# Filler matrix products on TensorE around the first group's x transposes during setup

A Trainium2 kernel in raw Bass, reviewed for correctness before it was run.

## The reference

~~~python
import numpy as np
import jax
import jax.numpy as jnp
def _softmax(x, axis=-1):
    return jax.nn.softmax(x, axis=axis)
def _gelu(x):
    return jax.nn.gelu(x, approximate=True)
def _silu(x):
    return jax.nn.silu(x)
def _sigmoid(x):
    return jax.nn.sigmoid(x)
def _layernorm(x, axis=-1, eps=1e-05):
    m = jnp.mean(x, axis=axis, keepdims=True)
    v = jnp.var(x, axis=axis, keepdims=True)
    return (x - m) / jnp.sqrt(v + eps)
def _scatter_add(tgt, idx, src, axis=0):
    return tgt.at[idx].add(src)
def _segment_sum(src, seg, n):
    return jax.ops.segment_sum(src, seg, n)
kernel_name = 'mk_prb_d1_jaxref_r8_35386a'
def setup_inputs(seed: int=0):
    np.random.seed(seed)
    _w = jnp.asarray
    def _L0_attn_setup():
        import jax, jax.numpy as jnp
        import numpy as np
        B, T, V = (4, 512, 128)
        NB = 64
        C = 32
        key = jax.random.key(seed)
        ks = jax.random.split(key, 8)
        return {'x': jax.random.normal(ks[0], (B, T, V), dtype=jnp.float32), 'basis': jax.random.normal(ks[1], (V, 2 * NB), dtype=jnp.float32), 'q_coeffs': jax.random.normal(ks[2], (C, 2 * NB), dtype=jnp.float32) * 0.02, 'k_coeffs': jax.random.normal(ks[3], (C, 2 * NB), dtype=jnp.float32) * 0.02, 'v_coeffs': jax.random.normal(ks[4], (C, 2 * NB), dtype=jnp.float32) * 0.02, 'o_coeffs': jax.random.normal(ks[5], (C, 2 * NB), dtype=jnp.float32) * 0.02, 'decay_logit': jnp.float32(3.0), 'out_scale': jnp.float32(0.1)}
    _L0_attn_in = _L0_attn_setup()
    def _L0_ffn_setup():
        import jax, jax.numpy as jnp
        import numpy as np
        B, S, H, I, E, K = (4, 256, 128, 512, 4, 2)
        def _layer_norm(h, g, b, eps=1e-05):
            mu = h.mean(-1, keepdims=True)
            var = ((h - mu) ** 2).mean(-1, keepdims=True)
            return (h - mu) * jax.lax.rsqrt(var + eps) * g + b
        key = jax.random.key(seed)
        ks = jax.random.split(key, 24)
        rn = lambda k, shape, s=0.02: jax.random.normal(k, shape, dtype=jnp.float32) * s
        z = lambda shape: jnp.zeros(shape, jnp.float32)
        o = lambda shape: jnp.ones(shape, jnp.float32)
        return {'x': rn(ks[0], (B, S, H), 1.0), 'router_w': rn(ks[1], (H, E)), 'router_b': z((E,)), 'load_balancer': o((E,)), 'sw_w1': rn(ks[2], (H, I)), 'sw_w3': rn(ks[3], (H, I)), 'sw_w2': rn(ks[4], (I, H)), 'me_eq_w': rn(ks[5], (H, H)), 'me_eq_b': z((H,)), 'me_wv': rn(ks[6], (H, H)), 'me_bv': z((H,)), 'me_wo': rn(ks[7], (H, H)), 'me_bo': z((H,)), 'me_c1w': rn(ks[8], (H, 2 * H)), 'me_c1b': z((2 * H,)), 'me_c2w': rn(ks[9], (2 * H, H)), 'me_c2b': z((H,)), 'ce_syn_w': rn(ks[10], (H, H)), 'ce_syn_b': z((H,)), 'ce_wv': rn(ks[11], (H, H)), 'ce_bv': z((H,)), 'ce_wo': rn(ks[12], (H, H)), 'ce_bo': z((H,)), 'ce_n1g': o((H,)), 'ce_n1b': z((H,)), 'ce_f1w': rn(ks[13], (H, 2 * H)), 'ce_f1b': z((2 * H,)), 'ce_f2w': rn(ks[14], (2 * H, H)), 'ce_f2b': z((H,)), 'ce_n2g': o((H,)), 'ce_n2b': z((H,)), 'ce_gen_w': rn(ks[15], (H, H)), 'ce_gen_b': z((H,)), 'ml_w1': rn(ks[16], (H, I)), 'ml_b1': z((I,)), 'ml_w2': rn(ks[17], (I, H)), 'ml_b2': z((H,))}
    _L0_ffn_in = _L0_ffn_setup()
    _d = {'L0_attn_x': _L0_attn_in['x'], 'L0_attn_basis': _L0_attn_in['basis'], 'L0_attn_q_coeffs': _L0_attn_in['q_coeffs'], 'L0_attn_k_coeffs': _L0_attn_in['k_coeffs'], 'L0_attn_v_coeffs': _L0_attn_in['v_coeffs'], 'L0_attn_o_coeffs': _L0_attn_in['o_coeffs'], 'L0_attn_decay_logit': _L0_attn_in['decay_logit'], 'L0_attn_out_scale': _L0_attn_in['out_scale'], 'L0_ffn_router_w': _L0_ffn_in['router_w'], 'L0_ffn_router_b': _L0_ffn_in['router_b'], 'L0_ffn_load_balancer': _L0_ffn_in['load_balancer'], 'L0_ffn_sw_w1': _L0_ffn_in['sw_w1'], 'L0_ffn_sw_w3': _L0_ffn_in['sw_w3'], 'L0_ffn_sw_w2': _L0_ffn_in['sw_w2'], 'L0_ffn_me_eq_w': _L0_ffn_in['me_eq_w'], 'L0_ffn_me_eq_b': _L0_ffn_in['me_eq_b'], 'L0_ffn_me_wv': _L0_ffn_in['me_wv'], 'L0_ffn_me_bv': _L0_ffn_in['me_bv'], 'L0_ffn_me_wo': _L0_ffn_in['me_wo'], 'L0_ffn_me_bo': _L0_ffn_in['me_bo'], 'L0_ffn_me_c1w': _L0_ffn_in['me_c1w'], 'L0_ffn_me_c1b': _L0_ffn_in['me_c1b'], 'L0_ffn_me_c2w': _L0_ffn_in['me_c2w'], 'L0_ffn_me_c2b': _L0_ffn_in['me_c2b'], 'L0_ffn_ce_syn_w': _L0_ffn_in['ce_syn_w'], 'L0_ffn_ce_syn_b': _L0_ffn_in['ce_syn_b'], 'L0_ffn_ce_wv': _L0_ffn_in['ce_wv'], 'L0_ffn_ce_bv': _L0_ffn_in['ce_bv'], 'L0_ffn_ce_wo': _L0_ffn_in['ce_wo'], 'L0_ffn_ce_bo': _L0_ffn_in['ce_bo'], 'L0_ffn_ce_n1g': _L0_ffn_in['ce_n1g'], 'L0_ffn_ce_n1b': _L0_ffn_in['ce_n1b'], 'L0_ffn_ce_f1w': _L0_ffn_in['ce_f1w'], 'L0_ffn_ce_f1b': _L0_ffn_in['ce_f1b'], 'L0_ffn_ce_f2w': _L0_ffn_in['ce_f2w'], 'L0_ffn_ce_f2b': _L0_ffn_in['ce_f2b'], 'L0_ffn_ce_n2g': _L0_ffn_in['ce_n2g'], 'L0_ffn_ce_n2b': _L0_ffn_in['ce_n2b'], 'L0_ffn_ce_gen_w': _L0_ffn_in['ce_gen_w'], 'L0_ffn_ce_gen_b': _L0_ffn_in['ce_gen_b'], 'L0_ffn_ml_w1': _L0_ffn_in['ml_w1'], 'L0_ffn_ml_b1': _L0_ffn_in['ml_b1'], 'L0_ffn_ml_w2': _L0_ffn_in['ml_w2'], 'L0_ffn_ml_b2': _L0_ffn_in['ml_b2']}
    _x0 = _d['L0_attn_x']
    _d['L0_attn_x'] = jax.random.normal(jax.random.fold_in(jax.random.key(seed), 1), (16, 512, 128), dtype=_x0.dtype)
    del _x0
    return _d
def reference(L0_attn_x, L0_attn_basis, L0_attn_q_coeffs, L0_attn_k_coeffs, L0_attn_v_coeffs, L0_attn_o_coeffs, L0_attn_decay_logit, L0_attn_out_scale, L0_ffn_router_w, L0_ffn_router_b, L0_ffn_load_balancer, L0_ffn_sw_w1, L0_ffn_sw_w3, L0_ffn_sw_w2, L0_ffn_me_eq_w, L0_ffn_me_eq_b, L0_ffn_me_wv, L0_ffn_me_bv, L0_ffn_me_wo, L0_ffn_me_bo, L0_ffn_me_c1w, L0_ffn_me_c1b, L0_ffn_me_c2w, L0_ffn_me_c2b, L0_ffn_ce_syn_w, L0_ffn_ce_syn_b, L0_ffn_ce_wv, L0_ffn_ce_bv, L0_ffn_ce_wo, L0_ffn_ce_bo, L0_ffn_ce_n1g, L0_ffn_ce_n1b, L0_ffn_ce_f1w, L0_ffn_ce_f1b, L0_ffn_ce_f2w, L0_ffn_ce_f2b, L0_ffn_ce_n2g, L0_ffn_ce_n2b, L0_ffn_ce_gen_w, L0_ffn_ce_gen_b, L0_ffn_ml_w1, L0_ffn_ml_b1, L0_ffn_ml_w2, L0_ffn_ml_b2):
    def _L0_attn_ref(x, basis, q_coeffs, k_coeffs, v_coeffs, o_coeffs, decay_logit, out_scale):
        import jax, jax.numpy as jnp
        import numpy as np
        B, T, V = (4, 512, 128)
        NB = 64
        C = 32
        q_w = basis @ q_coeffs.T
        k_w = basis @ k_coeffs.T
        v_w = basis @ v_coeffs.T
        o_w = basis @ o_coeffs.T
        queries = x @ q_w
        keys = x @ k_w
        values = x @ v_w
        scores = jnp.einsum('btc,bsc->bts', queries, keys)
        decay = jax.nn.sigmoid(decay_logit)
        t = x.shape[1]
        pos = jnp.arange(t)
        diff = pos[None, :] - pos[:, None]
        causal = (diff > 0).astype(x.dtype)
        decay_weights = decay ** jnp.maximum(diff - 1, 0).astype(x.dtype) * causal
        scores = scores * decay_weights[None]
        retrieved = jnp.einsum('bts,bsc->btc', scores, values)
        return retrieved @ o_w.T * out_scale
    def _L0_ffn_ref(x, router_w, router_b, load_balancer, sw_w1, sw_w3, sw_w2, me_eq_w, me_eq_b, me_wv, me_bv, me_wo, me_bo, me_c1w, me_c1b, me_c2w, me_c2b, ce_syn_w, ce_syn_b, ce_wv, ce_bv, ce_wo, ce_bo, ce_n1g, ce_n1b, ce_f1w, ce_f1b, ce_f2w, ce_f2b, ce_n2g, ce_n2b, ce_gen_w, ce_gen_b, ml_w1, ml_b1, ml_w2, ml_b2):
        import jax, jax.numpy as jnp
        import numpy as np
        B, S, H, I, E, K = (4, 256, 128, 512, 4, 2)
        def _layer_norm(h, g, b, eps=1e-05):
            mu = h.mean(-1, keepdims=True)
            var = ((h - mu) ** 2).mean(-1, keepdims=True)
            return (h - mu) * jax.lax.rsqrt(var + eps) * g + b
        logits = jnp.einsum('bsh,he->bse', x, router_w) + router_b + load_balancer
        rw, sel = jax.lax.top_k(logits, K)
        rw = jax.nn.softmax(rw, axis=-1)
        e0 = jax.nn.silu(x @ sw_w1) * (x @ sw_w3) @ sw_w2
        eq = x @ me_eq_w + me_eq_b
        sym = (eq @ me_wv + me_bv) @ me_wo + me_bo
        e1 = jax.nn.gelu(sym @ me_c1w + me_c1b, approximate=False) @ me_c2w + me_c2b
        syn = x @ ce_syn_w + ce_syn_b
        attn = (syn @ ce_wv + ce_bv) @ ce_wo + ce_bo
        h2 = _layer_norm(syn + attn, ce_n1g, ce_n1b)
        ff = jax.nn.relu(h2 @ ce_f1w + ce_f1b) @ ce_f2w + ce_f2b
        h2 = _layer_norm(h2 + ff, ce_n2g, ce_n2b)
        e2 = h2 @ ce_gen_w + ce_gen_b
        e3 = jax.nn.gelu(x @ ml_w1 + ml_b1, approximate=False) @ ml_w2 + ml_b2
        stack = jnp.stack([e0, e1, e2, e3], axis=2)
        gathered = jnp.take_along_axis(stack, sel[..., None], axis=2)
        return (rw[..., None] * gathered).sum(axis=2)
    x = L0_attn_x
    xn = _layernorm(x, axis=-1)
    x = x + _L0_attn_ref(xn, L0_attn_basis, L0_attn_q_coeffs, L0_attn_k_coeffs, L0_attn_v_coeffs, L0_attn_o_coeffs, L0_attn_decay_logit, L0_attn_out_scale) + _L0_ffn_ref(xn, L0_ffn_router_w, L0_ffn_router_b, L0_ffn_load_balancer, L0_ffn_sw_w1, L0_ffn_sw_w3, L0_ffn_sw_w2, L0_ffn_me_eq_w, L0_ffn_me_eq_b, L0_ffn_me_wv, L0_ffn_me_bv, L0_ffn_me_wo, L0_ffn_me_bo, L0_ffn_me_c1w, L0_ffn_me_c1b, L0_ffn_me_c2w, L0_ffn_me_c2b, L0_ffn_ce_syn_w, L0_ffn_ce_syn_b, L0_ffn_ce_wv, L0_ffn_ce_bv, L0_ffn_ce_wo, L0_ffn_ce_bo, L0_ffn_ce_n1g, L0_ffn_ce_n1b, L0_ffn_ce_f1w, L0_ffn_ce_f1b, L0_ffn_ce_f2w, L0_ffn_ce_f2b, L0_ffn_ce_n2g, L0_ffn_ce_n2b, L0_ffn_ce_gen_w, L0_ffn_ce_gen_b, L0_ffn_ml_w1, L0_ffn_ml_b1, L0_ffn_ml_w2, L0_ffn_ml_b2)
    return x
_drawn_inputs = setup_inputs
def setup_inputs(seed=0):
    import zlib
    import numpy as np
    out = dict(_drawn_inputs(seed))
    spreads = {'L0_ffn_router_b': (0.0, 0.8),
     'L0_ffn_load_balancer': (1.0, 0.6),
     'L0_ffn_me_eq_b': (0.0, 0.8),
     'L0_ffn_me_bv': (0.0, 0.8),
     'L0_ffn_me_bo': (0.0, 2.0),
     'L0_ffn_me_c1b': (0.0, 2.0),
     'L0_ffn_me_c2b': (0.0, 2.0),
     'L0_ffn_ce_syn_b': (0.0, 2.0),
     'L0_ffn_ce_bv': (0.0, 2.0),
     'L0_ffn_ce_bo': (0.0, 2.0),
     'L0_ffn_ce_n1g': (1.0, 0.6),
     'L0_ffn_ce_n1b': (0.0, 2.0),
     'L0_ffn_ce_f1b': (0.0, 2.0),
     'L0_ffn_ce_f2b': (0.0, 2.0),
     'L0_ffn_ce_n2g': (1.0, 0.6),
     'L0_ffn_ce_n2b': (0.0, 2.0),
     'L0_ffn_ce_gen_b': (0.0, 2.0),
     'L0_ffn_ml_b1': (0.0, 2.0),
     'L0_ffn_ml_b2': (0.0, 2.0)}
    factors = {'L0_ffn_router_w': 8.0,
     'L0_ffn_sw_w1': 8.0,
     'L0_ffn_sw_w3': 8.0,
     'L0_ffn_sw_w2': 8.0,
     'L0_ffn_me_eq_w': 8.0,
     'L0_ffn_me_wv': 8.0,
     'L0_ffn_me_wo': 8.0,
     'L0_ffn_me_c1w': 8.0,
     'L0_ffn_me_c2w': 8.0,
     'L0_ffn_ce_syn_w': 49.815,
     'L0_ffn_ce_wv': 47.562,
     'L0_ffn_ce_wo': 46.484,
     'L0_ffn_ce_f1w': 45.824,
     'L0_ffn_ce_f2w': 34.381,
     'L0_ffn_ce_gen_w': 26.579,
     'L0_ffn_ml_w1': 8.0,
     'L0_ffn_ml_w2': 8.0}
    for name, (base, spread) in spreads.items():
        noise = np.random.default_rng([zlib.crc32(name.encode()), seed]).standard_normal(out[name].shape)
        drawn = base * np.exp(spread * noise) if base else spread * noise
        out[name] = jnp.asarray(drawn.astype(out[name].dtype))
    for name, factor in factors.items():
        out[name] = (out[name] * factor).astype(out[name].dtype)
    return out
~~~

## The kernel before

This version passed the check below.

Parts that the change does not touch are left out, as marked.

~~~python
from contextlib import ExitStack
import concourse.bass as bass
from concourse import mybir
F32 = mybir.dt.float32
F32R = mybir.dt.float32r
I32 = mybir.dt.int32
ALU = mybir.AluOpType
ACT = mybir.ActivationFunctionType
AX = mybir.AxisListType
P = 128
GROUPS = 16
T = 512
NT = T // P
PAIRS = GROUPS // 2
C = 32
E = 4
I = 512
EPS = 1e-5
DMA_INC = 16
LOADS = [
    [("ce_x0", P + 1), ("ce_wv", P), ("ce_wo", P)],
    [("basisT", P), ("qkT", 4 * C), ("vcT", C), ("ocT", C), ("router", E)],
# ... lines 23 to 27 left out
COL, LOAD_OF, SPAN = {}, {}, []
# ... lines 29 to 36 left out
WCOLS = _at
VECS = ["me_bv", "me_bo", "me_c1b0", "me_c1b1", "ce_bv", "ce_bo", "n1g", "n1b", "f1b0", "f1b1", "f2b",
        "n2g", "n2b", "ml_b10", "ml_b11", "ml_b12", "ml_b13", "ml_b2"]
ROWS = {"gen_b": (0, P), "router_b": (P, E), "balancer": (P + E, E), "decay_logit": (P + 2 * E, 1),
        "out_scale": (P + 2 * E + 1, 1), "me_c2b": (P + 2 * E + 2, P)}
RCOLS = 2 * (P + E + 1)
# ... lines 43 to 46 left out
SCOLS = _at
WEIGHT_SPLITS = [(SPLIT["w1"], "sw_w1", 2 * I), (SPLIT["ml"], "ml_w1", I + 2 * P), (SPLIT["f2"], "f2w", 2 * P)]
FIRST_SPLITS = 2
EX_BANK = {3: 0, 0: 1, 2: 1, 1: 0}
TOKW = 2 * P + E
ZEROTH = T - 2
DIAGONALS = T + P - 1
UNITS = ([f"tok{t}" for t in range(NT)] + ["a0", "b0", "c0", "c1", "c2", "c3"]
         + [f"sc{t}" for t in range(NT)] + ["a1", "b1", "f1_0", "f1_1", "a2", "b2", "a3", "b3", "f2", "m0", "m1", "ut"])
NU = len(UNITS)
BANKS = 4
assert 2 * NU % BANKS == 0
class Group:
    def __init__(self, pair, off):
        self.pair, self.off = pair, off
        self.par = off % 2
    def next(self):
        return Group(self.pair, self.off + 1)
    def prev(self):
        return Group(self.pair, self.off - 1)
    def count(self, per, n):
        return self.pair * (2 * per) + (self.off * per + n)
# ... lines 69 to 81 left out
def build(nc: bass.Bass, x: bass.AP, weights: bass.AP, vecs: bass.AP, rows: bass.AP, out: bass.AP):
    with ExitStack() as ctx:
        def sb(name, shape, dt=F32):
            return ctx.enter_context(nc.sbuf_tensor(name, shape, dt))
        def sem(name):
            return ctx.enter_context(nc.semaphore(name))
        W = sb("W", [P, WCOLS])
        VEC = sb("VEC", [P, len(VECS)])
        ROW = sb("ROW", [P, RCOLS])
        WH = sb("WH", [P, SCOLS], F32R)
        WL = sb("WL", [P, SCOLS], F32R)
        TH = sb("TH", [P, TOKW], F32R)
        TL = sb("TL", [P, TOKW], F32R)
        tokb = sb("tokb", [P, P + E])
        ident = sb("ident", [P, P])
        center = sb("center", [P, P])
        me_b = sb("me_b", [P, 2])
# ... lines 99 to 112 left out
        X = [sb(f"X{k}", [P, NT, P]) for k in range(2)]
        OUT = [sb(f"OUT{k}", [P, NT, P]) for k in range(2)]
# ... lines 115 to 120 left out
        Q = sb("Q", [3 * C, T], F32R)
        K = sb("K", [3 * C, T], F32R)
# ... lines 123 to 153 left out
        S = [ctx.enter_context(nc.psum_tensor(f"S{b}", [P, T], F32)) for b in range(BANKS)]
        TR = ctx.enter_context(nc.psum_tensor("TR", [P, T], F32))
        EX = [ctx.enter_context(nc.psum_tensor(f"EX{b}", [P, NT, P], F32)) for b in range(2)]
        ATT = ctx.enter_context(nc.psum_tensor("ATT", [P, NT, P], F32))
# ... lines 158 to 217 left out
        ALL = [S[0], S[1], S[2], S[3], EX[0], EX[1], ATT]
        flat = [b[:, :] if len(b.shape) == 2 else b[:, :, :].rearrange("p t n -> p (t n)") for b in ALL]
        FIRST = ["ce1", "vT", "oT", "qk", "ce", "ce_b", "vo"]
        MM = FIRST + ["me1", "gen", "me2", "gen_b", "ml_b", "me", "me_b"]
        TAKEN = [name for name in MM if name not in ("ce1", "vT", "oT")]
        SETUP_EX = {"me1": 1, "gen": 0, "me2": 1, "gen_b": 0, "ml_b": 0, "me": 1, "me_b": 1}
        bank_of = [n % len(ALL) if n < len(FIRST) else ALL.index(EX[SETUP_EX[MM[n]]]) for n in range(len(MM))]
        def prod(name, rows_=P, cols=P):
            if name == "me_b":
# ... lines 227 to 229 left out
        def turns(eng, turn, tail):
            turn(Group(0, 0), True, False)
            turn(Group(0, 1), False, False)
            with eng.Fori(1, PAIRS - 1) as i:
                turn(Group(i, 0), False, False)
                turn(Group(i, 1), False, False)
            turn(Group(PAIRS - 1, 0), False, False)
            turn(Group(PAIRS - 1, 1), False, True)
            tail(Group(PAIRS - 1, 1))
        @block.sync
        def _(sp):
            def load_x(g):
                sp.dma_start(X[g.par][:, :, :], x[g.index()].rearrange("(t p) h -> p t h", p=P)) \
                    .then_inc(x_loaded[g.par], DMA_INC)
            load_x(Group(0, 0))
            for n, (a, b) in enumerate(SPAN):
                sp.dma_start(W[:, a:b], weights[:, a:b]).then_inc(w_loaded[n], DMA_INC)
            load_x(Group(0, 1))
            for name in ("gen_b", "me_c2b"):
                at, width = ROWS[name]
# ... lines 250 to 259 left out
            def turn(g, first, last):
                if not first:
                    store(g.prev())
                if two_more(g):
                    sp.wait_ge(att_added, g.count(1, 1))
                    load_x(Group(g.pair, g.off + 2))
            turns(sp, turn, store)
            for k in range(2):
                sp.wait_ge(out_stored[k], DMA_INC * PAIRS)
        @block.gpsimd
        def _(pool):
# ... lines 271 to 279 left out
            const(pool.memset(b2_rows[:, :].bitcast(F32), 0.0))
            const(pool.memset(ident[:, :], 0.0))
            const(pool.affine_select(out=ident[:, :], in_=ident[:, :], compare_op=ALU.not_equal, fill=1.0, base=0,
                                     pattern=[[-1, P]], channel_multiplier=1))
            const(pool.tensor_scalar(center[:, :], ident[:, :], 1.0, -1.0 / P, ALU.mult, ALU.add))
            const(pool.memset(earlier[:, :, :], 0.0))
            for e in range(1, E):
# ... lines 287 to 296 left out
            def norm_x(g):
                pool.wait_ge(x_stats, g.count(1, 1))
                norm("x", X[g.par], xn, x_normed)
            norm_x(Group(0, 0))
            def low_weights(splits):
                for n in splits:
# ... lines 303 to 308 left out
            def turn(g, first, last):
# ... lines 310 to 320 left out
                if two_more(g):
                    norm_x(Group(g.pair, g.off + 2))
            def root_u(g):
                pool.wait_ge(u_stats, g.count(1, 1))
# ... lines 325 to 329 left out
        def _(act):
# ... lines 331 to 362 left out
            high_weights(0)
            take_x(Group(0, 0))
            high_weights(1)
            act.wait_ge(w_loaded[LOAD_OF["gen_w"]], DMA_INC)
# ... lines 367 to 414 left out
        def _(dve):
# ... lines 416 to 444 left out
            assert step[0] == DECAY_STEPS
            x_moments(Group(0, 0))
            taken = [0]
            def product(name):
# ... lines 449 to 469 left out
            def x_low(g):
                dve.wait_ge(x_high, g.count(1, 1))
                dve.tensor_tensor(xl[g.par][:, :], TR[:, :], xh[g.par][:, :], ALU.subtract).then_inc(x_split, 1)
            x_low(Group(0, 0))
            dve.wait_ge(vec_loaded, DMA_INC)
            def fold_first():
# ... lines 476 to 487 left out
                took(dve.tensor_tensor(gen_bias[:, :], prod("gen_b"), row("gen_b"), ALU.add))
            def fold_bias3():
                product("ml_b")
                link(dve.tensor_copy(b2_high[:, :], prod("ml_b")))
                for at, what in ((0, "high"), (C, "low")):
                    dst = b2_rows[at:at + 1, :].rearrange("p (t n) -> p t n", t=NT)
                    high = b2_high[at:at + 1, :].unsqueeze(1).broadcast_to([1, NT, P])
                    full = prod("ml_b")[at:at + 1, :].unsqueeze(1).broadcast_to([1, NT, P])
                    if what == "high":
                        dve.tensor_copy(dst, high)
                    else:
                        took(dve.tensor_tensor(dst, full, high, ALU.subtract))
            def fold_last():
                me = slice(SPLIT["me"], SPLIT["me"] + 2 * P)
                product("me")
                dve.wait_ge(setup_mm, len(MM))
                link(dve.tensor_copy(WH[:, me], prod("me", cols=2 * P)))
                took(dve.tensor_tensor(WL[:, me], prod("me", cols=2 * P), WH[:, me], ALU.subtract))
                product("me_b")
                took(dve.tensor_tensor(me_b[:, :], prod("me_b", cols=2),
                                       VEC[:, VECS.index("me_c1b0"):VECS.index("me_c1b0") + 2], ALU.add))
            def mix(g, n, e):
                dve.wait_ge(ex_ready, g.count(E, n))
                for t in range(NT):
                    ins = dve.scalar_tensor_tensor(out=OUT[g.par][:, t, :], in0=EX[EX_BANK[e]][:, t, :],
                                                   scalar=coef[g.par][:, t, e:e + 1], in1=OUT[g.par][:, t, :],
                                                   op0=ALU.mult, op1=ALU.add)
                ins.then_inc(ex_taken, 1)
            def expert2_scale(g):
                dve.wait_ge(u_rstd, g.count(1, 1))
                dve.wait_ge(ex_ready, g.count(E, 4))
                for t in range(NT):
                    ins = dve.scalar_tensor_tensor(out=e2[:, t, :], in0=EX[EX_BANK[2]][:, t, :],
                                                   scalar=rstd["u"][:, t:t + 1], in1=gen_bias[:, :],
                                                   op0=ALU.mult, op1=ALU.add)
                ins.then_inc(ex_taken, 1)
            def expert1(g):
                dve.wait_ge(ex_taken, g.count(E, 2))
                mix(g, 3, 1)
            def expert2_add(g):
                dve.wait_ge(ex_taken, g.count(E, 4))
                for t in range(NT):
                    ins = dve.scalar_tensor_tensor(out=OUT[g.par][:, t, :], in0=e2[:, t, :],
                                                   scalar=coef[g.par][:, t, 2:3], in1=OUT[g.par][:, t, :],
                                                   op0=ALU.mult, op1=ALU.add)
                ins.then_inc(out_ready, 1)
            def u_moments(g):
                dve.wait_ge(unit_ready, g.count(NU, NU))
                for t in range(NT):
                    ins = dve.bn_stats(stats["u"][:, t, :], S[g.bank("ut")][:, t * P:(t + 1) * P])
                ins.then_inc(released[g.bank("ut")], 1)
            def u_combine(g):
                dve.drain()
                for t in range(NT):
                    ins = dve.bn_aggr(mv["u"][:, t, :], stats["u"][:, t, :])
                ins.then_inc(u_stats, 1)
            def expert0(g):
                dve.wait_ge(ex_taken, g.count(E, 1))
                mix(g, 2, 0)
            def turn(g, first, last):
                def unit(name):
                    dve.wait_ge(unit_ready, g.count(NU, UNITS.index(name) + 1))
                    return S[g.bank(name)], released[g.bank(name)]
                if not first:
                    u_moments(g.prev())
                for t in range(NT):
                    dve.wait_ge(z_taken, g.count(NT, t + 1))
                    dve.tensor_tensor(pl[:, t, :], S[g.bank(f"tok{t}")][:, P:TOKW], tokb[:, :], ALU.add) \
                        .then_inc(released[g.bank(f"tok{t}")], 1)
                for t in range(NT):
                    b = g.bank(f"tok{t}")
                    dve.wait_ge(released[b], g.uses_before(f"tok{t}") + 1)
                    dve.bn_stats(stats["c"][:, t, :], pl[:, t, 0:P])
                dve.drain()
                for t in range(NT):
                    ins = dve.bn_aggr(mv["c"][:, t, :], stats["c"][:, t, :])
                ins.then_inc(c_stats, 1)
                def masked_scores():
                    for s in range(NT):
                        n = (s + 1) * P
                        sc, free = unit(f"sc{s}")
                        dve.tensor_tensor(pr[:, s, 0:n], sc[:, 0:n], mask[:, T - n:T], ALU.mult).then_inc(free, 1)
                def silu(j):
                    dve.wait_ge(th_ready, g.count(4, j + 1))
                    a, a_free = S[g.bank(f"a{j}")], released[g.bank(f"a{j}")]
                    dve.scalar_tensor_tensor(out=gate[:, j, :], in0=th[:, j, :], scalar=1.0, in1=a[:, :],
                                             op0=ALU.add, op1=ALU.mult).then_inc(a_free, 1)
                    b, b_free = unit(f"b{j}")
                    dve.wait_ge(a_free, g.uses_before(f"a{j}") + 1)
                    dve.tensor_tensor(hid[0][:, j, :], gate[:, j, :], b[:, :], ALU.mult).then_inc(b_free, 1)
                dve.wait_ge(qk_high, g.count(2, 1))
                dve.tensor_tensor(Q[C:2 * C, :], qk_bank[C:2 * C, :], Q[C:2 * C, :], ALU.subtract)
                silu(0)
                dve.wait_ge(qk_high, g.count(2, 2))
                dve.tensor_tensor(K[2 * C:3 * C, :], qk_bank[3 * C:4 * C, :], K[C:2 * C, :], ALU.subtract) \
                    .then_inc(qk_split, 1)
                if first:
                    x_moments(g.next())
                    dve.wait_ge(mask_loaded, DMA_INC)
                masked_scores()
                if first:
                    fold_first()
                if not first:
                    expert0(g.prev())
                    u_combine(g.prev())
                dve.wait_ge(h2_high, g.count(1, 1))
                dve.tensor_tensor(h2l[:, :], h2[:, :], h2h[:, :], ALU.subtract).then_inc(h2_low, 1)
                silu(1)
                if first:
                    fold_second()
                rs = [0]
                def route(ins):
                    rs[0] += 1
                    ins.then_inc(route_step, 1)
                    dve.wait_ge(route_step, g.count(ROUTE_STEPS, rs[0]))
                logit = pl[:, :, P:P + E]
                mine = logit.unsqueeze(3).broadcast_to([P, NT, E, E])
                other = logit.unsqueeze(2).broadcast_to([P, NT, E, E])
                route(dve.tensor_tensor(same[:, :, :, :], other, mine, ALU.is_equal))
                route(dve.tensor_tensor(same[:, :, :, :], same[:, :, :, :],
                                        earlier[:, :, :].unsqueeze(1).broadcast_to([P, NT, E, E]), ALU.mult))
                route(dve.tensor_tensor(more[:, :, :, :], other, mine, ALU.is_gt))
                route(dve.tensor_tensor(more[:, :, :, :], more[:, :, :, :], same[:, :, :, :], ALU.add))
                route(dve.tensor_reduce(rank[:, :, :], more[:, :, :, :], AX.X, ALU.add))
                route(dve.scalar_tensor_tensor(out=top[:, :, :], in0=rank[:, :, :], scalar=1.5, in1=logit,
                                               op0=ALU.is_lt, op1=ALU.mult))
                route(dve.tensor_reduce(topsum[:, :], top[:, :, :], AX.X, ALU.add))
                dve.scalar_tensor_tensor(out=lean[:, :, :], in0=topsum[:, :].unsqueeze(2).broadcast_to([P, NT, E]),
                                         scalar=-0.5, in1=logit, op0=ALU.mult, op1=ALU.add).then_inc(lean_ready, 1)
                route(dve.tensor_scalar(half[:, :, :], rank[:, :, :], 1.5, 0.5, ALU.is_lt, ALU.mult))
                if first:
                    fold_bias3()
                else:
                    expert1(g.prev())
                    expert2_scale(g.prev())
                wait(dve, out_stored[g.par], g.half(DMA_INC, 0))
                dve.wait_ge(att_ready, g.count(1, 1))
                dve.tensor_tensor(OUT[g.par][:, :, :], ATT[:, :, :], X[g.par][:, :, :], ALU.add) \
                    .then_inc(att_added, 1)
                silu(2)
                dve.wait_ge(tlean_ready, g.count(1, 1))
                route(dve.scalar_tensor_tensor(out=coef[g.par][:, :, :], in0=tlean[:, :, :], scalar=1.0,
                                               in1=half[:, :, :], op0=ALU.add, op1=ALU.mult))
                assert rs[0] == ROUTE_STEPS
                silu(3)
                if first:
                    fold_last()
                else:
                    expert2_add(g.prev())
                f2, free = unit("f2")
                dve.scalar_tensor_tensor(out=u[:, :], in0=f2[:, :], scalar=vec("f2b"), in1=h2[:, :],
                                         op0=ALU.add, op1=ALU.add).then_inc(free, 1)
                dve.wait_ge(att_added, g.count(1, 1))
                for t in range(NT):
                    ins = dve.scalar_tensor_tensor(out=OUT[g.par][:, t, :], in0=row("me_c2b"),
                                                   scalar=coef[g.par][:, t, 1:2], in1=OUT[g.par][:, t, :],
                                                   op0=ALU.mult, op1=ALU.add)
                ins.then_inc(bias1_added, 1)
                if not last:
                    x_low(g.next())
                dve.wait_ge(bias1_added, g.count(1, 1))
                mix(g, 1, 3)
                if two_more(g):
                    x_moments(Group(g.pair, g.off + 2))
            def tail(g):
                u_moments(g)
                u_combine(g)
                expert0(g)
                expert1(g)
                expert2_scale(g)
                expert2_add(g)
            turns(dve, turn, tail)
        @block.tensor
        def _(pe):
            done = [0]
            def setup(name, n_out, lhsT, rhs=None, rows_=P):
                assert MM[done[0]] == name
                before = [n for n in range(done[0]) if bank_of[n] == bank_of[done[0]]]
                if before:
                    after(MM[before[-1]])
                pairs = ((lhsT, rhs),) if rhs is not None else lhsT
                for n, (a, b) in enumerate(pairs):
                    ins = pe.matmul(prod(name, rows_, n_out), a, b, start=(n == 0), stop=(n == len(pairs) - 1))
                ins.then_inc(setup_mm, 1)
                done[0] += 1
            def after(name):
                pe.wait_ge(setup_took, TAKEN.index(name) + 1)
            pe.wait_ge(w_loaded[LOAD_OF["ce_x0"]], DMA_INC)
            setup("ce1", P + 1, w("ce_wv"), w("ce_x0"))
            pe.wait_ge(w_loaded[LOAD_OF["basisT"]], DMA_INC)
            setup("vT", P, w("vcT"), w("basisT"), C)
            setup("oT", P, w("ocT"), w("basisT"), C)
            setup("qk", 4 * C, w("basisT"), w("qkT"))
            pe.wait_ge(pool_const, POOL_CONSTS)
            pe.wait_ge(ce_linked, 2)
            setup("ce", P, ((ce_x1[:, :], w("ce_wo")), (w("ce_x0", 0, P), ident[:, :])))
            pe.wait_ge(ce_linked, 3)
            setup("ce_b", P, ((bcast[:, 0, :], w("ce_wo")), (bcast[:, 3, :], ident[:, :])))
            pe.wait_ge(setup_act, 2)
            setup("vo", P, vT[:, :], oT[:, :])
            def turn_x(g):
                for t in range(NT):
                    pe.wait_ge(x_normed, g.count(NT, t + 1))
                    ins = pe.transpose(TR[:, t * P:(t + 1) * P], xn[:, t, :], ident[:, :])
                ins.then_inc(x_turned, 1)
            turn_x(Group(0, 0))
            def fold_first():
                pe.wait_ge(w_loaded[LOAD_OF["me_x0"]], DMA_INC)
                setup("me1", P + 1, w("me_wv"), w("me_x0"))
                pe.wait_ge(setup_act, ACT_SETUP)
                setup("gen", P, center[:, :], gen_s[:, :])
            def fold_second():
                after("me1")
                setup("me2", P + 1, w("me_wo"), me_x1[:, :])
                setup("gen_b", P, bcast[:, 1, :], w("gen_w"))
            def fold_bias3():
                after("gen_b")
                setup("ml_b", P, bcast[:, 2, :], ident[:, :])
            def fold_last():
                after("me2")
                setup("me", 2 * P, me_x2[:, 0:P], w("me_c1w"))
                for j in range(2):
                    ins = pe.matmul(prod("me_b")[:, j:j + 1], w("me_c1w", j * P, P),
                                    me_x2[:, P:P + 1], start=True, stop=True)
                ins.then_inc(setup_mm, 1)
            after("vo")
            def project(g, e, unit, weight):
                b = g.bank(unit)
                pe.wait_ge(released[b], g.uses_before(unit) + 1)
                if e == 3:
                    pe.matmul(EX[EX_BANK[3]][:, :, :].rearrange("p t n -> p (t n)"), ones[:, :], b2_rows[:, :],
                              start=True, stop=False)
                for t in range(NT):
                    for j in range(4):
                        ins = pe.matmul(EX[EX_BANK[e]][:, t, :], hid[e][:, j, t * P:(t + 1) * P],
                                        weight[:, j * P:(j + 1) * P], start=(e == 0 and j == 0),
                                        stop=(j == 3 and (e == 0 or t == NT - 1)))
                ins.then_inc(ex_ready, 1)
            def expert1(g):
                pe.wait_ge(ex_taken, g.count(E, 1))
                b = g.bank("m1")
                pe.wait_ge(released[b], g.uses_before("m1") + 1)
                for t in range(NT):
                    for j in range(2):
                        ins = pe.matmul(EX[EX_BANK[1]][:, t, :], hid[1][:, j, t * P:(t + 1) * P],
                                        w("me_c2w", j * P, P), start=(j == 0), stop=(j == 1))
                ins.then_inc(ex_ready, 1)
            def expert2(g):
                pe.wait_ge(ex_taken, g.count(E, 2))
                for t in range(NT):
                    ins = pe.matmul(EX[EX_BANK[2]][:, t, :], u[:, t * P:(t + 1) * P], gen_c[:, :],
                                    start=True, stop=True)
                ins.then_inc(ex_ready, 1)
            def turn(g, first, last):
                def fill(name):
                    wait(pe, released[g.bank(name)], g.uses_before(name))
                    return S[g.bank(name)]
                def three(name, col, hi, lo):
                    bank = fill(name)
                    wh, wl = WH[:, col:col + P], WL[:, col:col + P]
                    pe.matmul(bank[:, :], wh, hi, start=True, stop=False)
                    pe.matmul(bank[:, :], wh, lo, start=False, stop=False)
                    pe.matmul(bank[:, :], wl, hi, start=False, stop=True).then_inc(unit_ready, 1)
                h, l = xh[g.par][:, :], xl[g.par][:, :]
                pe.wait_ge(x_split, g.count(1, 1))
                for t in range(NT):
                    bank = fill(f"tok{t}")
                    pe.matmul(bank[:, 0:TOKW], h[:, t * P:(t + 1) * P], TH[:, :], start=True, stop=False)
                    pe.matmul(bank[:, 0:TOKW], h[:, t * P:(t + 1) * P], TL[:, :], start=False, stop=False)
                    pe.matmul(bank[:, 0:TOKW], l[:, t * P:(t + 1) * P], TH[:, :], start=False, stop=True) \
                        .then_inc(unit_ready, 1)
                wait(pe, att_added, g.count(1, 0))
                wh, wl = (m[:, SPLIT["qk"]:SPLIT["qk"] + 4 * C] for m in (WH, WL))
                pe.matmul(qk_bank, wh, h, start=True, stop=False)
                pe.matmul(qk_bank, wh, l, start=False, stop=False)
                pe.matmul(qk_bank, wl, h, start=False, stop=True).then_inc(qk_ready, 1)
                def gates(j):
                    three(f"a{j}", SPLIT["w1"] + j * P, h, l)
                    three(f"b{j}", SPLIT["w3"] + j * P, h, l)
                if first:
                    fold_first()
                    pe.wait_ge(split_low, 1)
                gates(0)
                if first:
                    pe.wait_ge(split_low, 2)
                for j in range(4):
                    three(f"c{j}", SPLIT["ml"] + j * P, h, l)
                pe.wait_ge(qk_split, g.count(1, 1))
                for s in range(NT):
                    if s == NT - 1:
                        for t in range(NT):
                            pe.wait_ge(c_normed, g.count(NT, t + 1))
                            ins = pe.transpose(TR[:, t * P:(t + 1) * P], n1[:, t, :], ident[:, :])
                        ins.then_inc(c_turned, 1)
                    bank = fill(f"sc{s}")
                    pe.matmul(bank[:, 0:(s + 1) * P], K[:, s * P:(s + 1) * P], Q[:, 0:(s + 1) * P],
                              start=True, stop=True).then_inc(unit_ready, 1)
                gates(1)
                if first:
                    fold_second()
                else:
                    expert1(g.prev())
                    expert2(g.prev())
                pe.wait_ge(h2_low, g.count(1, 1))
                three("f1_0", SPLIT["f1"], h2h[:, :], h2l[:, :])
                three("f1_1", SPLIT["f1"] + P, h2h[:, :], h2l[:, :])
                if first:
                    fold_bias3()
                b = g.bank(f"sc{NT - 1}")
                pe.wait_ge(released[b], g.uses_before(f"sc{NT - 1}") + 1)
                for t in range(NT):
                    for s in range(t, NT):
                        ins = pe.matmul(ATT[:, t, :], pr[:, s, t * P:(t + 1) * P], z[:, s, :],
                                        start=(s == t), stop=(s == NT - 1))
                ins.then_inc(att_ready, 1)
                if first:
                    fold_last()
                gates(2)
                gates(3)
                if first:
                    after("ml_b")
                    pe.wait_ge(split_low, len(WEIGHT_SPLITS))
                    pe.wait_ge(half_done, 1)
                    pe.wait_ge(w_loaded[LOAD_OF["ml_w2"]], DMA_INC)
                else:
                    pe.wait_ge(ex_taken, g.prev().count(E, 3))
                project(g, 3, "c3", w("ml_w2"))
                bank = fill("f2")
                for j in range(2):
                    pe.wait_ge(hid_low, g.count(2, j + 1))
                    wh, wl = (m[:, SPLIT["f2"] + j * P:SPLIT["f2"] + (j + 1) * P] for m in (WH, WL))
                    pe.matmul(bank[:, :], wh, hidh[:, j, :], start=(j == 0), stop=False)
                    pe.matmul(bank[:, :], wh, hidl[:, j, :], start=False, stop=False)
                    ins = pe.matmul(bank[:, :], wl, hidh[:, j, :], start=False, stop=(j == 1))
                ins.then_inc(unit_ready, 1)
                pe.wait_ge(h2_ready, g.count(1, 1))
                if not last:
                    turn_x(g.next())
                if first:
                    pe.wait_ge(setup_took, len(TAKEN))
                else:
                    pe.wait_ge(ex_taken, g.prev().count(E, 4))
                project(g, 0, "b3", scaled)
                three("m0", SPLIT["me"], h, l)
                three("m1", SPLIT["me"] + P, h, l)
                b = g.bank("f2")
                pe.wait_ge(released[b], g.uses_before("f2") + 1)
                bank = fill("ut")
                for t in range(NT):
                    ins = pe.transpose(bank[:, t * P:(t + 1) * P], u[:, t * P:(t + 1) * P], ident[:, :])
                ins.then_inc(unit_ready, 1)
            def tail(g):
                expert1(g)
                expert2(g)
            turns(pe, turn, tail)
ROUTE_STEPS = 9
DECAY_STEPS = 10
POOL_CONSTS = 12
ACT_SETUP = 6
def kernel(**inputs):
    import numpy as np
    import concourse.bacc as bacc
    from concourse.bass_utils import run_bass_kernel_spmd
    a = {k[7:] if k.startswith("L0_ffn_") else k: np.asarray(v) for k, v in inputs.items()}
    def chunks(m):
        return np.concatenate([m[j * P:(j + 1) * P] for j in range(m.shape[0] // P)], axis=1)
    basis_t = a["L0_attn_basis"].T
    q, k = a["L0_attn_q_coeffs"].T, a["L0_attn_k_coeffs"].T
    packed = {
        "basisT": basis_t, "qkT": np.concatenate([q, q, k, k], axis=1),
        "vcT": a["L0_attn_v_coeffs"].T, "ocT": a["L0_attn_o_coeffs"].T,
        "ce_x0": np.concatenate([a["ce_syn_w"].T, a["ce_syn_b"][:, None]], axis=1),
        "ce_wv": a["ce_wv"], "ce_wo": a["ce_wo"], "router": a["router_w"], "gen_w": a["ce_gen_w"],
        "sw_w1": a["sw_w1"], "sw_w3": a["sw_w3"],
        "me_x0": np.concatenate([a["me_eq_w"].T, a["me_eq_b"][:, None]], axis=1),
        "me_wv": a["me_wv"], "me_wo": a["me_wo"], "me_c1w": a["me_c1w"],
        "ml_w1": a["ml_w1"], "f1w": a["ce_f1w"],
        "f2w": chunks(a["ce_f2w"]), "sw_w2": chunks(a["sw_w2"]), "me_c2w": chunks(a["me_c2w"]),
        "ml_w2": chunks(a["ml_w2"]),
    }
    weights = np.concatenate([packed[name] for load in LOADS for name, _ in load], axis=1)
    c1b, f1b, mlb = (a[n].reshape(-1, P) for n in ("me_c1b", "ce_f1b", "ml_b1"))
    vecs = {"me_bv": a["me_bv"], "me_bo": a["me_bo"], "me_c1b0": c1b[0], "me_c1b1": c1b[1],
            "ce_bv": a["ce_bv"], "ce_bo": a["ce_bo"], "n1g": a["ce_n1g"], "n1b": a["ce_n1b"],
            "f1b0": f1b[0], "f1b1": f1b[1], "f2b": a["ce_f2b"], "n2g": a["ce_n2g"], "n2b": a["ce_n2b"],
            "ml_b10": mlb[0], "ml_b11": mlb[1], "ml_b12": mlb[2], "ml_b13": mlb[3],
            "ml_b2": a["ml_b2"]}
    row = np.concatenate([a["ce_gen_b"], a["router_b"], a["load_balancer"],
                          a["L0_attn_decay_logit"].reshape(1), a["L0_attn_out_scale"].reshape(1),
                          a["me_c2b"]])
    arrays = {
        "x": np.ascontiguousarray(a["L0_attn_x"]),
        "weights": np.ascontiguousarray(weights),
        "vecs": np.ascontiguousarray(np.stack([vecs[n] for n in VECS], axis=1)),
        "rows": np.ascontiguousarray(row[None, :]),
    }
    nc = bacc.Bacc("TRN2", target_bir_lowering=False, num_devices=1)
    args = [nc.dram_tensor(n, v.shape, mybir.dt.from_np(v.dtype), kind="ExternalInput").ap()
            for n, v in arrays.items()]
    out = nc.dram_tensor("out", (GROUPS, T, P), F32, kind="ExternalOutput").ap()
    build(nc, *args, out)
    r = run_bass_kernel_spmd(nc, [arrays], core_ids=[0])
    return r.results[0]["out"]
~~~

## The change

The change keeps TensorE busy while it waits for the first group's normalised x, so that its clock does not fall back before the main loop starts. It issues four throwaway 128x128 products before the first `turn_x`, one between each pair of its transposes, and four behind it. The products multiply the identity by columns of `W` that are already loaded and go to a corner of the `EX[1]` bank, whose contents are never used. Later calls of `turn_x` keep the default `between=0` and are unchanged.

~~~diff
--- before.py
+++ after.py
@@ -684,14 +684,21 @@
             pe.wait_ge(ce_linked, 3)
             setup("ce_b", P, ((bcast[:, 0, :], w("ce_wo")), (bcast[:, 3, :], ident[:, :])))
             pe.wait_ge(setup_act, 2)
             setup("vo", P, vT[:, :], oT[:, :])
-            def turn_x(g):
+            def idle_products(count):
+                for _ in range(count):
+                    pe.matmul(EX[1][:, 0, :], ident[:, :], W[:, 0:P], start=True, stop=True)
+            def turn_x(g, between=0):
                 for t in range(NT):
                     pe.wait_ge(x_normed, g.count(NT, t + 1))
                     ins = pe.transpose(TR[:, t * P:(t + 1) * P], xn[:, t, :], ident[:, :])
+                    if t < NT - 1:
+                        idle_products(between)
                 ins.then_inc(x_turned, 1)
-            turn_x(Group(0, 0))
+            idle_products(IDLE_BEFORE)
+            turn_x(Group(0, 0), IDLE_BETWEEN)
+            idle_products(IDLE_BEHIND)
             def fold_first():
                 pe.wait_ge(w_loaded[LOAD_OF["me_x0"]], DMA_INC)
                 setup("me1", P + 1, w("me_wv"), w("me_x0"))
                 pe.wait_ge(setup_act, ACT_SETUP)
@@ -841,8 +848,11 @@
                 expert2(g)
             turns(pe, turn, tail)
 ROUTE_STEPS = 9
 DECAY_STEPS = 10
+IDLE_BEFORE = 4
+IDLE_BETWEEN = 1
+IDLE_BEHIND = 4
 POOL_CONSTS = 12
 ACT_SETUP = 6
 def kernel(**inputs):
     import numpy as np
~~~

## The check

The check is the build for the chip, then a run in the instruction-level simulator with its race detector on. The run must end, and the outputs must be finite and agree with the reference within bounds. The ways it can end:

A. it passes
B. a data race: two accesses to the same memory (SBUF, PSUM or DRAM) that nothing orders, a PSUM bank conflict among them
C. a semaphore race: a wait that different increments can meet, or an increment or clear that is not ordered with a wait and can change what the wait sees
D. deadlock or hang: instructions wait on each other for ever, whether the build finds the cycle, the simulator stops, or the run times out
E. NaN or inf turns up in an output or on the way
F. wrong values: finite, but they differ from the reference by more than the check allows
G. a read of memory that was never written or still holds another tile's data, or an access out of bounds
H. the build refuses the kernel: no space, an operand or instruction that the hardware rules do not allow, or a check of the builder such as low-precision accumulation
I. the chip stops the program with an error

## The review, before the run

**Scope.** The only new instructions are `pe.matmul(EX[1][:, 0, :], ident[:, :], W[:, 0:P], start=True, stop=True)`, issued 4 + 3 + 4 = 11 times. All of them fall between `setup("vo", ...)` and `after("vo")`. They add no wait and no increment.

**Operands: safe.**
- `ident` is covered by `pe.wait_ge(pool_const, POOL_CONSTS)`, which precedes `setup("ce", ...)`.
- `W[:, 0:P]` lies inside load 0, which starts with `("ce_x0", P + 1)`. TensorE waits for that load before `ce1`.
- Both operands are fp32, and the output is 128 columns inside one 2 KiB bank. No build rule looks broken.

**Semaphores: safe.** `setup_mm`, `x_turned` and `unit_ready` keep their counts. `ins` in `turn_x` is assigned before the filler call and is not overwritten by it. The last transpose therefore still carries `.then_inc(x_turned, 1)`. No new wait exists, so no deadlock arises.

**TR bank: safe.** The transposes write `TR`, and the fillers write another bank.

**EX[1] after setup: safe.** `me1` is the next setup product there, and TensorE writes it in program order behind the fillers. Its `start=True` overwrites whatever they left. The first expert product, `project(g, 3, ...)`, goes to `EX[0]`. The fillers are complete single products, and no accumulation group is open in `EX[1]` when they run, so none loses its written-bits.

**EX[1] before and during the fillers: the doubtful place.** The bank allocation is `ALL = [S[0], S[1], S[2], S[3], EX[0], EX[1], ATT]`, and the first seven products use `n % len(ALL)`. With `FIRST = ["ce1", "vT", "oT", "qk", "ce", "ce_b", "vo"]` this gives:
- `ce1`, `vT`, `oT` and `qk` go to S0 to S3.
- `ce` is index 4 and goes to EX[0].
- `ce_b` is index 5 and goes to EX[1].
- `vo` is index 6 and goes to ATT.

So `EX[1]` holds `ce_b`. `setup` is called with `n_out = P`, so `ce_b` appears to occupy columns 0 to 127, the same columns as `EX[1][:, 0, :]`. The body of `prod` is partly hidden, but only `me_b` has a special case.

`ce_b` is in `TAKEN`, so a consumer reads it from PSUM and reports through `setup_took`. VectorE drains these products with `product(...)` in order, `qk`, `ce`, `ce_b`, `vo`, before its first `x_low`.

Each wait between the `ce_b` matmul and the first filler was tested as a possible order:
- `ce_linked >= 3` guards the inputs of `ce_b` and comes before it.
- `setup_act >= 2` precedes `vo`. It appears to be ScalarE's copies of `vT` and `oT`, made from S1 and S2. It says nothing about a read of `ce_b`.
- `setup("vo")` finds no earlier product in ATT, so it makes no `after(...)` call.
- `x_normed` inside `turn_x` follows Pool's norm, which depends on VectorE's `x_moments(Group(0, 0))`. That call stands before the product drain.

The first wait that covers the reader is `after("vo")`, and it stands behind all eleven fillers. The old code needed nothing earlier: `setup("me1")` protects the bank itself with `after(MM[before[-1]])`, which is `after("ce_b")`. The filler helper bypasses that guard.

In time the overlap is also likely. The four `IDLE_BEFORE` products follow `vo` at once, while VectorE must first finish splitting `qk` and `ce`. The filler result is the first 128 columns of `ce_x0`, so a late reader would build the token bias from wrong numbers. Even with disjoint columns the conflict would remain: the Trainium skill's PSUM page says a TensorE write and a VectorE access to one bank and quadrant at the same time is a collision. The race detector should report the unordered write before any value is compared.

**Numerics.** Nothing else changes. The leftover values are finite and are overwritten.

**Least trust:** the target `EX[1][:, 0, :]` in `idle_products`, against the pending read of `ce_b`.

Chances: A 5%, B 87%, C 1%, D 1%, E 1%, F 3%, G 1%, H 1%, I 0%.

Forecast: B

## The result

The version failed with a data race.

~~~text
PsumBankConflict: PSUM bank conflict (core 0): DVE READ(EX1) and the earlier PE WRITE(EX1) both use PSUM bank 6, partitions 0-31, and nothing orders them: the earlier instruction is PE instruction #13 and engine DVE is only synchronized with PE instructions through #8. Two engines may not access one 2048-byte PSUM bank within the same 32-partition quadrant at the same time, reads included and whether or not their bytes overlap (here partitions 0-127 on PE and 0-127 on DVE): the bank is one single-ported RAM per partition and the hardware does not arbitrate. On trn2 the NEFF runs to completion and NRT reports TRAINIUM_NC_ERROR_TYPE_PSUM_COLLISION (NRT_EXEC_COMPLETED_WITH_ERR, code 1004), a colliding read can return corrupted data and a colliding Activation or DVE write is mostly dropped; measured for every pairing of a PE write, an Activation read or write and a DVE read or write in one block, clean across quadrants and across banks. Order the two with a semaphore wait, or put them on different banks. (neuron-cc's scheduler fences such pairs, in a pass concourse does not run; Tile serializes the accesses to each PSUM bank.)
Prior Instruction I-1791 :  PE Matmult out=[dt.float32@EX1_set:[[512, 128], [1, 128]]] in=[dt.float32@W_set:[[4806, 128], [1, 128]], dt.float32@ident_set:[[128, 128], [1, 128]]] start_tensor_calc=True stop_tensor_calc=True tile_size=(128, 128) tile_position=(0, 0) 
Current Instruction I-775 : DVE TensorCopy wait:S[setup_mm]>=6 out=[dt.float32@tokb_set:[[132, 128], [1, 128]]] in=[dt.float32@EX1_set:[[512, 128], [1, 128]]]  update:S[setup_took]++1
~~~

## The repair

A later version passed the same check. Against the failing version:

~~~diff
--- before.py
+++ after.py
@@ -679,31 +679,31 @@
             setup("oT", P, w("ocT"), w("basisT"), C)
             setup("qk", 4 * C, w("basisT"), w("qkT"))
             pe.wait_ge(pool_const, POOL_CONSTS)
             pe.wait_ge(ce_linked, 2)
             setup("ce", P, ((ce_x1[:, :], w("ce_wo")), (w("ce_x0", 0, P), ident[:, :])))
             pe.wait_ge(ce_linked, 3)
             setup("ce_b", P, ((bcast[:, 0, :], w("ce_wo")), (bcast[:, 3, :], ident[:, :])))
             pe.wait_ge(setup_act, 2)
             setup("vo", P, vT[:, :], oT[:, :])
-            def idle_products(count):
+            def idle_products(count, cols):
                 for _ in range(count):
-                    pe.matmul(EX[1][:, 0, :], ident[:, :], W[:, 0:P], start=True, stop=True)
+                    pe.matmul(S[1][:, 0:cols], ident[:, :], W[:, 0:cols], start=True, stop=True)
             def turn_x(g, between=0):
                 for t in range(NT):
                     pe.wait_ge(x_normed, g.count(NT, t + 1))
                     ins = pe.transpose(TR[:, t * P:(t + 1) * P], xn[:, t, :], ident[:, :])
                     if t < NT - 1:
-                        idle_products(between)
+                        idle_products(between, P // 2)
                 ins.then_inc(x_turned, 1)
-            idle_products(IDLE_BEFORE)
+            idle_products(IDLE_BEFORE, P // 2)
             turn_x(Group(0, 0), IDLE_BETWEEN)
-            idle_products(IDLE_BEHIND)
+            idle_products(IDLE_BEHIND, P)
             def fold_first():
                 pe.wait_ge(w_loaded[LOAD_OF["me_x0"]], DMA_INC)
                 setup("me1", P + 1, w("me_wv"), w("me_x0"))
                 pe.wait_ge(setup_act, ACT_SETUP)
                 setup("gen", P, center[:, :], gen_s[:, :])
             def fold_second():
                 after("me1")
                 setup("me2", P + 1, w("me_wo"), me_x1[:, :])
                 setup("gen_b", P, bcast[:, 1, :], w("gen_w"))
@@ -843,19 +843,19 @@
                 for t in range(NT):
                     ins = pe.transpose(bank[:, t * P:(t + 1) * P], u[:, t * P:(t + 1) * P], ident[:, :])
                 ins.then_inc(unit_ready, 1)
             def tail(g):
                 expert1(g)
                 expert2(g)
             turns(pe, turn, tail)
 ROUTE_STEPS = 9
 DECAY_STEPS = 10
-IDLE_BEFORE = 4
+IDLE_BEFORE = 2
 IDLE_BETWEEN = 1
 IDLE_BEHIND = 4
 POOL_CONSTS = 12
 ACT_SETUP = 6
 def kernel(**inputs):
     import numpy as np
     import concourse.bacc as bacc
     from concourse.bass_utils import run_bass_kernel_spmd
     a = {k[7:] if k.startswith("L0_ffn_") else k: np.asarray(v) for k, v in inputs.items()}
~~~

## Which parts matter

Each of these was run through the same check:

- only the part of the repair at lines 852 to 852 (from `IDLE_BEFORE = 4`) of the failing version: failed with a data race, as before
- the repair without its part at lines 852 to 852 (from `IDLE_BEFORE = 4`) of the failing version: passed the check

## Why

**The fault.** `idle_products` writes `EX[1][:, 0, :]` while that bank still holds a setup product that VectorE has not read. The first seven products take banks by `n % len(ALL)` over `ALL = [S[0], S[1], S[2], S[3], EX[0], EX[1], ATT]`. `ce_b` has index 5, so it lies in `EX[1]`. `setup("ce_b", P, ...)` gives it 128 columns, the same ones the filler writes.

`ce_b` is in `TAKEN`, so its reader reports through `setup_took`. The message names that reader: a VectorE TensorCopy from `EX1` to `tokb` that waits for `setup_mm` >= 6 and increments `setup_took`. The sixth setup product is `ce_b`.

**Order of events.**
- TensorE finishes `ce_b` and raises `setup_mm` to 6.
- It passes `pe.wait_ge(setup_act, 2)` and issues `vo`, which has no earlier product in `ATT` to wait for.
- It then issues the four fillers of `idle_products(IDLE_BEFORE)`. No wait on `setup_took` stands before them. The first such wait is `after("vo")`, behind all eleven fillers.
- VectorE reads `EX1` knowing only that `ce_b` is done.

Counting matmuls from 1 fits the message: `ce1`, `vT`, `oT` and `qk` are 1 to 4, `ce` is 5 and 6, `ce_b` is 7 and 8, `vo` is 9, and the first four fillers are 10 to 13. VectorE is synchronised through #8, the last matmul of `ce_b`. The conflicting write is #13, the fourth filler, with `W` and `ident` as inputs.

In the reported order the read comes after the filler. The copy would therefore fetch identity times `W[:, 0:P]`, the first 128 columns of `ce_x0`, into the 128 bias columns of `tokb`. Every group adds `tokb` in `pl`. The check stopped at the race, so these values were not compared.

The unchanged code guards this reuse. For `me1`, the next setup product in `EX[1]`, `setup` calls `after(MM[before[-1]])`, which is `after("ce_b")`. The filler calls `pe.matmul` directly and skips that guard.

**The repair.** The line that matters is `pe.matmul(S[1][:, 0:cols], ident[:, :], W[:, 0:cols], start=True, stop=True)`. `S[1]` held `vT`, index 1. `vo` multiplies the SBUF copies `vT` and `oT` behind `pe.wait_ge(setup_act, 2)`, so by then `S[1]` has been read out. The copying lines are left out above, but the wait's place and the passing run agree with this. Later main-loop writes to `S[1]` come from TensorE itself, in program order; each unit opens with `start=True` or is a transpose, and the VectorE readers shown wait for `unit_ready`, or for `z_taken` or `th_ready`, which lines left out above raise. This is a cure: as far as the lines shown and the passing run tell, no unread data is overwritten and every reader of the bank is ordered against the fillers.

The line `IDLE_BEFORE = 2` has nothing to do with it. Alone it still failed with a data race, and the repair without it passed.

The narrower width, `P // 2`, was not tested apart from the bank change. The message says that the conflict holds "whether or not their bytes overlap", so narrowing alone in `EX[1]` should still fail (not run). Keeping `EX[1]` and calling `after("ce_b")`, a wait for `setup_took` >= 3, before the first filler should also order the two (not run). It could delay the fillers.

**Not settled.** Nothing above shows whether the fillers improve the kernel's time, or why the width and the count were reduced.

## On a chip

It can fail there too. The Trainium skill's PSUM page says that a TensorE write and a VectorE read meeting in one bank and quadrant raise a collision error and can return wrong data; even without such a meeting, a filler that lands before the read replaces `ce_b`, so `tokb` takes wrong numbers (this second point rests on the code). If VectorE happened to finish its read before the first filler wrote, this fault would not show; nothing fixes the order.

## The review in hindsight

The review forecast the right letter for the right cause. The deciding step was computing the bank of each early product from `n % len(ALL)`, which put `ce_b` in `EX[1]`. It then tested each wait before the fillers (`ce_linked`, `setup_act`, `x_normed`) and found none that covers the read of `ce_b`.

It also saw that `setup` carries the guard `after(MM[before[-1]])` and that the helper goes around it. It expected the race detector to speak before any comparison of values, and that is what happened. The message confirms VectorE as the reader and `setup_mm` >= 6 as its only order. No real flaw stands in the argument.

## What to carry to other kernels

When a change adds throwaway work that writes to PSUM, treat its target bank like any other reuse: compute which earlier result lies there, and find the wait on that result's reader. A helper that calls the engine directly loses the guards that the usual wrapper inserts, so compare it with the wrapper line by line. Fewer throwaway instructions did not supply the missing order, as the run with only the smaller count showed. Check that the bank's last reader has already been waited for, and that whatever writes or reads the bank next is ordered behind the throwaway work.
